# A change to a kernel

A Trainium2 kernel in raw Bass. Each change is traced through the code before it is run; then its result is given, and at the end why.

## The inputs

From the reference program:

~~~python
kernel_name = 'mk_seq_preln_d4_jaxref_r8_49b393'
~~~

The reference program's inputs, by name, type and shape:

~~~text
L0_attn_x: float32 [2, 512, 256]
L0_attn_Wq: float32 [256, 2048]
L0_attn_bq: float32 [2048]
L0_attn_Wk: float32 [256, 2048]
L0_attn_bk: float32 [2048]
L0_attn_Wv: float32 [256, 2048]
L0_attn_bv: float32 [2048]
L0_attn_Wo: float32 [2048, 256]
L0_attn_bo: float32 [256]
L0_ffn_router: float32 [256, 8]
L0_ffn_w_up_gate: float32 [8, 256, 352]
L0_ffn_w_down: float32 [8, 176, 256]
L0_ffn_shared_w_up_gate: float32 [256, 1408]
L0_ffn_shared_w_down: float32 [704, 256]
L1_attn_ln1_w: float32 [256]
L1_attn_ln1_b: float32 [256]
L1_attn_ln2_w: float32 [256]
L1_attn_ln2_b: float32 [256]
L1_attn_time_decay: float32 [256]
L1_attn_time_first: float32 [256]
L1_attn_tmk: float32 [256]
L1_attn_tmv: float32 [256]
L1_attn_tmr: float32 [256]
L1_attn_Wk: float32 [256, 256]
L1_attn_Wv: float32 [256, 256]
L1_attn_Wr: float32 [256, 256]
L1_attn_Wo: float32 [256, 256]
L1_attn_cmk: float32 [256]
L1_attn_cmr: float32 [256]
L1_attn_Wck: float32 [1024, 256]
L1_attn_Wcv: float32 [256, 1024]
L1_attn_Wcr: float32 [256, 256]
L1_ffn_wg: float32 [256, 8]
L1_ffn_fc1_w: float32 [8, 256, 1024]
L1_ffn_fc1_b: float32 [8, 1024]
L1_ffn_fc2_w: float32 [8, 1024, 256]
L1_ffn_fc2_b: float32 [8, 256]
L2_attn_norm_w: float32 [256]
L2_attn_in_proj_w: float32 [1024, 256]
L2_attn_conv_w: float32 [512, 1, 4]
L2_attn_conv_b: float32 [512]
L2_attn_x_proj_w: float32 [33, 512]
L2_attn_dt_w: float32 [512, 1]
L2_attn_dt_b: float32 [512]
L2_attn_A_log: float32 [512, 16]
L2_attn_D_param: float32 [512]
L2_attn_out_proj_w: float32 [256, 512]
L2_ffn_w_gate_up: float32 [2048, 256]
L2_ffn_w_proj: float32 [256, 1024]
L3_attn_wq: float32 [256, 256]
L3_attn_wk: float32 [256, 64]
L3_attn_wv: float32 [256, 64]
L3_attn_wo: float32 [256, 256]
L3_ffn_Wr: float32 [16, 256]
L3_ffn_bias: float32 [16]
L3_ffn_Wg: float32 [16, 256, 128]
L3_ffn_Wu: float32 [16, 256, 128]
L3_ffn_Wd: float32 [16, 128, 256]
L3_ffn_sWg: float32 [256, 128]
L3_ffn_sWu: float32 [256, 128]
L3_ffn_sWd: float32 [128, 256]
~~~

## The kernel

This version passes the check below. Parts that the changes do not touch are left out, as marked.

~~~python
from contextlib import ExitStack
import concourse.bass as bass
from concourse import mybir
import numpy as np
F32 = mybir.dt.float32
F32R = mybir.dt.float32r
BF16 = mybir.dt.bfloat16
U32 = mybir.dt.uint32
ALU = mybir.AluOpType
ACT = mybir.ActivationFunctionType
AX = mybir.AxisListType
P = 128
BATCH, SEQ, DM = 2, 512, 256
TOK = BATCH * SEQ
TT = TOK // P
KT = DM // P
ST = SEQ // P
# ... lines 18 to 35 left out
def build(nc, t, out):
    ctx = ExitStack()
    with ctx:
# ... lines 39 to 42 left out
        psum = ctx.enter_context(nc.psum_tensor("psum", [P, 8, 512], F32))
        bank = [psum[:, i, :] for i in range(8)]
# ... lines 45 to 62 left out
        ident_bf = sb("ident_bf", [P, P], BF16)
# ... lines 64 to 72 left out
        before = sb("before", [P, P], BF16)
        ones_bf = sb("ones_bf", [P, P], BF16)
# ... lines 75 to 86 left out
        s_x = sem("x_loaded")
# ... lines 88 to 90 left out
        s_var = sem("ln_variance_ready")
        s_rstd = sem("ln_rstd_ready")
        s_norm = sem("ln_tile_normalised")
# ... lines 94 to 131 left out
        s_res = sem("residual_added")
        ADDED = {"a0": 4, "m1": 8, "f1": 12, "m2": 16, "f2": 20, "a3": 24, "f3": 28}
# ... lines 134 to 153 left out
        def routing(g, w, wo_, ranks):
# ... lines 155 to 160 left out
            g.first = w.take(f"{name}_first", [P, TT, routed])
# ... lines 162 to 166 left out
            g.s_router, g.s_logits, g.s_diff, g.s_exp, g.s_chosen, g.s_count, g.s_weight = routing_sems
            g.turn = routings.next() + 1
        def gated(name, routed, shared, hidden, wo_, before_=None):
# ... lines 170 to 174 left out
            def parted(what, shape):
                at = wo_.at
                return (wo_.take(f"{name}_{what}", shape), w.take(f"{name}_{what}_high", shape, F32R),
                        nc.alloc_sbuf_tensor_at(f"{name}_{what}_low", shape, F32R, offset=at))
# ... lines 179 to 185 left out
            g.s_w, g.s_gu, g.s_silu, g.s_h, g.s_turn, g.s_hT, g.s_acc, g.s_res = gated_sems
# ... lines 187 to 199 left out
        for name, n in (("L1_attn_ln1_w", 2), ("L1_attn_ln1_b", 2), ("L1_attn_ln2_w", 2), ("L1_attn_ln2_b", 2),
# ... lines 201 to 203 left out
            ROWS_B[name] = sum(n_ for _, n_ in ROWS_B.values()), n
# ... lines 205 to 245 left out
        LOADED = {"m1": 16 * 7, "m2": 16 * 12, "a3": 16 * 16, "f3_router": 16 * 18}
# ... lines 247 to 250 left out
        s_mix = sem("m1_mix_ready")
        s_kvr_mm = sem("m1_kvr_product")
        s_kvr = sem("m1_kvr_ready")
        s_arg = sem("m1_exponent_ready")
        s_ex = sem("m1_exp_ready")
        s_y1 = sem("m1_recurrence_ready")
        s_o1_mm = sem("m1_out_product")
        s_x1 = sem("m1_mixed_ready")
# ... lines 259 to 268 left out
        ex = Gated()
        ex.name, ex.routed, ex.experts = "f1", EXPERTS1, EXPERTS1
        w, wo_ = work.fresh(), w_odd.fresh()
        routing(ex, w, wo_, 2)
# ... lines 273 to 292 left out
        ROWS_OF = ((0, 1), (1, 2), (2, 4), (4, 8))
# ... lines 294 to 459 left out
        s_high3 = sem("a3_high_part_ready")
        s_low3 = sem("a3_low_part_ready")
# ... lines 462 to 475 left out
        for c, (tile_, b) in enumerate(((0, 0), (None, 0), (0, 1), (None, 1), (1, 0), (1, 1))):
            toks = slice(b * SEQ, (b + 1) * SEQ)
            if tile_ is None:
# ... lines 479 to 538 left out
        def _(sp):
            sp.dma_start(x[:], t["L0_attn_x"].rearrange("b (j p) d -> p (b j) d", p=P)).then_inc(s_x, 16)
# ... lines 541 to 585 left out
            sp.wait_ge(ffn0.s_res, 4)
            sp.dma_start(ex.router[:], t["L1_ffn_wg"].rearrange("(k p) e -> p k e", p=P)).then_inc(ex.s_router, 16)
# ... lines 588 to 591 left out
            def load_rows(c):
                first, end = ROWS_OF[c]
                sp.dma_start(rows_in[:, first:end], slot_rows[first * CAP1:end * CAP1, :].rearrange("(e h p) d -> p e h d", p=P, h=CT)
# ... lines 595 to 605 left out
            sp.wait_ge(s_res, ADDED["m1"])
            sp.wait_ge(s_zeros, 1)
            sp.dma_start(slot_rows.rearrange("(p s) d -> p s d", p=P), taken[:, 0, 0:1, :].broadcast_to([P, 2 * TT, DM])
                         ).then_inc(s_cleared, 16)
            load_ternary(0)
            sp.dma_start(fc2_b[:], t["L1_ffn_fc2_b"].rearrange("(a e) d -> a e d", a=1).broadcast_to([P, EXPERTS1, DM])).then_inc(s_rows_b, 16)
# ... lines 612 to 640 left out
            for N in range(2 * STATE):
# ... lines 642 to 644 left out
                sp.dma_start(c_wide[N % 2][:], c_rows[n:n + 1, :].broadcast_to([P, TOK])).then_inc(s_cw[N % 2], 16)
# ... lines 646 to 690 left out
            for s, (e, b, m) in enumerate(g.steps):
                if m is not None:
                    if m >= WB:
                        sp.wait_ge(s_wh_mul, g.step0 + s - WB + 1)
                    sp.dma_start(g.share[m % WB][:], share_rows[e:e + 1, b * SEQ:(b + 1) * SEQ].broadcast_to([P, SEQ])
                                 ).then_inc(s_wb[m % WB], 16)
            for c in range(4):
                sp.wait_ge(s_res, ADDED["f3"] - 3 + c)
# ... lines 699 to 701 left out
        def _(pool):
# ... lines 703 to 714 left out
            ch.step(pool.tensor_copy(ident_bf[:], ident[:]))
            ch.step(pool.memset(ones_bf[:], 1.0))
# ... lines 717 to 720 left out
            ch.step(pool.affine_select(before[:], ones_bf[:], pattern=[[1, P]], base=0, channel_multiplier=-1,
# ... lines 722 to 726 left out
            def ln_rstd(n):
                pool.wait_ge(s_var, n + 1)
                pool.tensor_tensor(rstd[:], var_eps[:], half_neg[:], ALU.pow).then_inc(s_rstd, 1)
            def put_tokens():
                pool.wait_ge(s_cleared, 16)
                pool.wait_ge(s_norm, TT * 6)
                pool.wait_ge(ex.s_weight, ex.turn)
# ... lines 734 to 762 left out
            def spread_and_states():
                pool.wait_ge(s_norm, TT * 8)
# ... lines 765 to 785 left out
            def clear_stacks():
                pool.wait_ge(s_o5_mm, 4)
                pool.wait_ge(s_norm, TT * 9)
# ... lines 789 to 803 left out
            def clear_v():
                pool.wait_ge(s_res, ADDED["f2"])
                ch.step(pool.memset(v_all3[:], 0.0))
                ch.sync()
                pool.memset(v_all3[:, :, :, DH3:DH3 + 1], 1.0).then_inc(s_clear3, 1)
            def low_parts(g):
                for n, (value, high, low) in enumerate(to_split(g)):
                    pool.wait_ge(s_g_high, g.pieces0 + n + 1)
                    pool.tensor_tensor(low, value, high.bitcast(F32), ALU.subtract).then_inc(s_g_low, 1)
            pool.wait_ge(s_const, 1)
            ln_rstd(0)
            for n in range(1, LNS):
                ln_rstd(n)
                if n == 1:
                    low_parts(ffn0)
                if n == 5:
                    put_tokens()
                    take_outputs()
                if n == 7:
                    spread_and_states()
                if n == 8:
                    clear_stacks()
                    sum_squares()
                if n == 9:
                    clear_v()
                if n == 4:
                    pool.wait_ge(s_x1, 4)
                    pool.wait_ge(s_mix, 10)
                    for j in range(TT - 1):
                        ch.step(pool.tensor_tensor(x[:, j], x[:, j], xn[:, j], ALU.add))
                    ch.sync()
                    pool.tensor_tensor(x[:, TT - 1], x[:, TT - 1], xn[:, TT - 1], ALU.add).then_inc(s_sum, 1)
        @block.tensor
        def _(pe):
            def ln_turn(n, src, m=None):
                for b in range(BATCH):
                    for k in range(KT):
                        for j in range(ST):
                            if k == 0:
                                pe.wait_ge(s_norm, TT * n + b * ST + j + 1)
# ... lines 844 to 852 stand in the diff
                    pe.wait_ge(s_wkv0[u], 32 * i + 32)
                for k in range(KT):
                    mm = pe.matmul(bank[1][:], wkv0[u][:, 0, k, :], xnT[:, k, b * SEQ:(b + 1) * SEQ],
                                   start=(k == 0), stop=(k == KT - 1))
                mm.then_inc(s_k_mm, 1)
                pe.wait_ge(s_v, n)
                for j in range(ST):
                    for k in range(KT):
                        s0 = b * SEQ + j * P
                        mm = pe.matmul(bank[2][:, j * P:(j + 1) * P], xnT[:, k, s0:s0 + P], wkv0[u][:, 1, k, :],
                                       start=(k == 0), stop=(k == KT - 1))
                mm.then_inc(s_v_mm, 1)
            def scores(n):
                pe.wait_ge(s_q, n + 1)
                pe.wait_ge(s_k, n + 1)
                for j in (3, 2, 0, 1):
                    if j == 1 and not early(n, 1):
                        pe.wait_ge(s_pT1, n)
                    o = bank[3 + T_AT[j] // 512][:, T_AT[j] % 512:T_AT[j] % 512 + (j + 1) * P]
                    pe.matmul(o, qT[:, j * P:(j + 1) * P], kT[:, 0:(j + 1) * P], start=True, stop=False)
                    mm = pe.matmul(o[:, j * P:(j + 1) * P], ident_bf[:], mask_bf[:], start=False, stop=True)
                    if j != 2:
                        mm.then_inc(s_sc, 1)
            def turned_at(at):
                return (bank[0], bank[7], bank[5][:, 256:])[at // 512][:, at % 512:at % 512 + P]
            def turn_prob(n):
                pe.wait_ge(s_prob, n + 1)
                for i in (0, 1, 3, 2):
                    for j in range(i, ST):
                        at = S_AT[i] + (j - i) * P
                        mm = pe.transpose(turned_at(at),
                                          prob[:, T_AT[j] + i * P:T_AT[j] + (i + 1) * P], ident[:])
                    if i != 1:
                        mm.then_inc(s_pT_mm, 1)
            def attend(n, b):
                pe.wait_ge(s_v, n + 1)
# ... lines 889 to 940 left out
            def open_sums(c):
                pe.matmul(bank[c], ones_bf[0:1, :], zero_row[:], start=True, stop=True)
            def route(g, n, bias=None):
                pe.wait_ge(s_xT0, 2 * n + 2)
                pe.wait_ge(s_xT1, 2 * n + 2)
                pe.wait_ge(g.s_router, 16 * g.turn)
                for j in range(TT):
                    if bias is not None:
                        pe.matmul(bank[7][:, j * g.routed:(j + 1) * g.routed], ones_row[:], bias[:], start=True, stop=False)
                    for k in range(KT):
                        mm = pe.matmul(bank[7][:, j * g.routed:(j + 1) * g.routed], xnT[:, k, j * P:(j + 1) * P],
                                       g.router[:, k, :], start=(k == 0 and bias is None), stop=(k == KT - 1))
                mm.then_inc(g.s_logits, 1)
            def count_before(g):
                n = g.ranks * TT * g.routed
                pe.wait_ge(g.s_chosen, g.turn)
                pe.matmul(bank[7][:, 0:n], before[:], g.chosen[:, 0].rearrange("p j e -> p (j e)"), start=True, stop=False)
                pe.matmul(bank[7][:, 0:n], ones_bf[:], g.chosen[:, 1].rearrange("p j e -> p (j e)"),
                          start=False, stop=True).then_inc(g.s_count, 1)
            def wide_up(g, s):
                e, b, _ = g.steps[s]
# ... lines 962 to 969 left out
            def wide_down(g, s):
                e, b, _ = g.steps[s]
# ... lines 972 to 976 left out
            def gated_layer(g):
                steps = (g.pairs + g.single) * ST
                pe.wait_ge(g.s_weight, g.turn)
# ... lines 980 to 999 left out
                def turn(half, q, j, s):
# ... lines 1001 to 1014 left out
                def stage(what, half, q, j, back):
                    a = at(half, q, j, back)
                    if a is not None:
                        what(*a, g.steps0 + a[0] * steps + a[1] * ST + a[2])
                def step(half, q, j):
                    stage(gate_up, half, q, j, 0)
                    stage(turn, half, q, j, 1)
                    stage(down, half, q, j, 2)
                for half in range(2):
                    if half:
                        pe.wait_ge(g.s_res, 2 * g.half0 + 2)
# ... lines 1026 to 1034 left out
                        for j in range(ST):
                            step(half, g.pairs, j)
                    last, end = g.pairs + g.single - 1, g.steps0 + (half + 1) * steps
                    turn(half, last, ST - 1, end - 1)
                    down(half, last, ST - 2, end - 2)
                    down(half, last, ST - 1, end - 1)
            wt = Count()
            def turn_weights(jobs):
                for dst, blocks in jobs:
                    n = wt.next()
                    if n >= 4:
                        pe.wait_ge(s_wt, n - 3)
                    for c, src in enumerate(blocks):
                        o = bank[(0, 1, 4, 5)[n % 4]][:, c * P:(c + 1) * P]
                        if src.dtype == BF16:
                            mm = pe.matmul(o, src, ident_bf[:], start=True, stop=True)
                        else:
                            mm = pe.transpose(o, src, ident[:])
                    mm.then_inc(s_wt_mm, 1)
            def feature_major(wT, src, banks, m_n, done):
                for m in range(m_n):
                    for b in range(BATCH):
                        for k in range(KT):
                            mm = pe.matmul(bank[banks + m * BATCH + b], wT[:, k, m * P:(m + 1) * P],
                                           src[:, k, b * SEQ:(b + 1) * SEQ], start=(k == 0), stop=(k == KT - 1))
                        mm.then_inc(done, 1)
            def token_major(wT, src, banks, k_n, done):
                for j in range(TT):
                    for k in range(k_n):
                        mm = pe.matmul(bank[banks + j // 2][:, (j % 2) * DM:(j % 2 + 1) * DM], src[:, k, j * P:(j + 1) * P],
                                       wT[:, k, :], start=(k == 0), stop=(k == k_n - 1))
                    if j % 2:
                        mm.then_inc(done, 1)
            def recurrence1():
                pe.wait_ge(s_rows_b, 16 * len(ROWS_B))
                pe.wait_ge(ffn0.s_res, 4)
                pe.transpose(bank[7][:, 0:40], rows_b[:], ident[0:40, 0:40]).then_inc(s_cols_mm, 1)
# ... lines 1072 to 1078 stand in the diff
                feature_major(wT1["Wv"], xv, 4, KT, s_kvr_mm)
# ... lines 1080 to 1088 stand in the diff
                for m in range(MT):
                    for b in range(BATCH):
                        n = m * BATCH + b
                        if n >= 4:
                            pe.wait_ge(s_relu, n - 3)
                        for k in range(KT):
                            mm = pe.matmul(bank[4 + n % 4], wT1["Wck"][:, k, m * P:(m + 1) * P],
                                           ck[:, k, b * SEQ:(b + 1) * SEQ], start=(k == 0), stop=(k == KT - 1))
                        mm.then_inc(s_hid_mm, 1)
                pe.wait_ge(s_hid, MT * BATCH)
                token_major(wT1["Wcv"], hh, 4, MT, s_kv_mm)
            def experts1():
                def turn_slots(e):
                    c = (0, 1, 2, 2, 3, 3, 3, 3)[e]
                    pe.wait_ge(s_rows_in[c % 2], 16 * (c // 2) + 16)
                    if e:
                        pe.wait_ge(s_slots, e)
                    for k in range(KT):
                        for h in range(CT):
                            mm = pe.transpose(bank[4][:, k * CAP1 + h * P:k * CAP1 + (h + 1) * P],
                                              rows_in[:, e, h, k * P:(k + 1) * P], ident[:])
                    mm.then_inc(s_slots_mm, 1)
                def hidden(e):
                    pe.wait_ge(s_fc1[e % 2], FC1_0 + 16 * (e // 2) + 16)
                    pe.wait_ge(s_slots, e + 1)
                    for c in range(4):
                        if 4 * e + c >= 2:
                            pe.wait_ge(s_gelu, 4 * e + c - 1)
                        for m in range(2):
                            for k in range(KT):
                                mm = pe.matmul(bank[5 + c % 2][:, m * CAP1:(m + 1) * CAP1],
                                               fc1[e % 2][:, k, (2 * c + m) * P:(2 * c + m + 1) * P],
                                               slots[e % 2][:, k, :], start=(k == 0), stop=(k == KT - 1))
                        mm.then_inc(s_fc1_mm, 1)
                def outputs(e):
                    pe.wait_ge(s_fc2[e % 2], FC2_0 + 16 * (e // 2) + 16)
                    pe.wait_ge(s_gelu, 4 * e + 4)
                    if e >= 2:
                        pe.wait_ge(s_eo, e - 1)
                    for h in range(CT):
                        for m in range(MT):
# ... lines 1130 to 1135 stand in the diff
                    if e + 1 < EXPERTS1:
                        turn_slots(e + 1)
                    if e:
                        outputs(e - 1)
                outputs(EXPERTS1 - 1)
            def state_space2():
                pe.wait_ge(s_res, ADDED["f1"])
                pe.wait_ge(s_w1, LOADED["m2"])
                turn_weights(turns2)
                for c in range(CT2):
# ... lines 1146 to 1151 stand in the diff
                pe.wait_ge(s_xpT, 1)
                def project(m, banks, done):
                    for b in range(BATCH):
                        for k in range(KT):
                            mm = pe.matmul(bank[banks + b], inT[:, k, m * P:(m + 1) * P], xnT[:, k, b * SEQ:(b + 1) * SEQ],
                                           start=(k == 0), stop=(k == KT - 1))
                    mm.then_inc(done, 1)
                for c in range(CT2):
                    if c >= 2:
                        pe.wait_ge(s_in, c - 1)
                    project(c, 4 + 2 * (c % 2), s_in_mm)
                for c in range(CT2):
                    pe.wait_ge(s_u, c + 1)
                    for b in range(BATCH):
                        src = u2[:, c, b * SEQ:(b + 1) * SEQ]
                        pe.matmul(bank[2 + b], dtT[:, c, :], src, start=(c == 0), stop=(c == CT2 - 1))
                        mm = pe.matmul(bank[b][0:96], bcT[:, c].rearrange("p r n -> p (r n)"), src,
                                       start=(c == 0), stop=(c == CT2 - 1))
                mm.then_inc(s_ssm_mm, 1)
                def spread(N, n, c):
                    if not early(N, 1):
                        pe.wait_ge(s_scan, 2 * N + c - 1)
                    for b in range(BATCH):
                        mm = pe.matmul(bank[4 + 2 * c + b], select[:, bass.ds(n, 1), :].rearrange("p a c -> p (a c)"),
                                       bc2[:, b * SEQ:(b + 1) * SEQ], start=True, stop=True)
                    mm.then_inc(s_B_mm, 1)
                def add_state(N, c):
                    pe.wait_ge(s_hc, 2 * N + c + 1)
                    for b in range(BATCH):
                        mm = pe.matmul(bank[2 * c + b], ident[:], hc2[c][:, b, :], start=False, stop=True,
                                       skip_group_check=True)
                    mm.then_inc(s_y_mm, 1)
                pe.wait_ge(s_const, 2)
                pe.wait_ge(s_bc, 2)
                for half in range(2):
                    if half:
                        pe.wait_ge(s_y5, 2)
                        pe.wait_ge(s_sz, 2)
                    for c in range(4):
                        open_sums(c)
                    for c in range(2):
                        spread(STATE * half, 0, c)
                    with pe.Fori(0, STATE - 1) as n:
                        for c in range(2):
                            spread(STATE * half + n + 1, n + 1, c)
                            add_state(STATE * half + n, c)
                    for c in range(2):
                        add_state(STATE * half + STATE - 1, c)
                    pe.wait_ge(s_scan, 2 * STATE * (half + 1))
                    for c in range(2):
                        project(CT2 + 2 * half + c, 4 + 2 * c, s_z_mm)
                pe.wait_ge(s_y5, 4)
                token_major(outT, u2, 0, CT2, s_o5_mm)
            def ternary2():
                pe.wait_ge(s_tern, 3)
                pe.wait_ge(s_y5, 4)
                pe.wait_ge(s_sz, 4)
# ... lines 1209 to 1214 stand in the diff
                    open_sums(c)
                def gate_up(n):
                    b, m = n // MT, n % MT
                    if n >= 2:
                        pe.wait_ge(s_h6, n - 1)
                    for half in range(2):
                        for k in range(KT):
                            for part in (x_hi, x_lo):
                                mm = pe.matmul(bank[4 + 2 * (n % 2) + half], guT[:, k, (half * MT + m) * P:(half * MT + m + 1) * P],
                                               part[:, k, b * SEQ:(b + 1) * SEQ], start=(k == 0 and part is x_hi),
                                               stop=(k == KT - 1 and part is x_lo))
                    mm.then_inc(s_gu6_mm, 1)
                def down(n):
                    b, m = n // MT, n % MT
                    for part, ready in ((h_hi, s_hhi), (h_lo, s_hlo)):
                        pe.wait_ge(ready, n + 1)
                        for j in range(ST):
                            mm = pe.matmul(bank[2 * b + j // 2][:, (j % 2) * DM:(j % 2 + 1) * DM], part[n % 2][:, j * P:(j + 1) * P],
                                           prT[:, m, :], start=False, stop=True, skip_group_check=True)
                    mm.then_inc(s_down6, 1)
                for n in range(BATCH * MT + 1):
                    if n < BATCH * MT:
                        gate_up(n)
                    if n:
                        down(n - 1)
                pe.wait_ge(s_ssq, BATCH * MT)
                for j in range(TT):
# ... lines 1242 to 1248 stand in the diff
                    if n < 4:
                        pe.wait_ge(s_xT0, 9 + b)
                        pe.wait_ge(s_xT1, 9 + b)
                    else:
                        pe.wait_ge(s_low3, n - 3)
                    for k in range(KT):
                        mm = pe.matmul(bank[bank_][0:rows], wT[k], xnT[:, k, b * SEQ:(b + 1) * SEQ], start=(k == 0), stop=(k == KT - 1))
                    mm.then_inc(s_qk3_mm, 1)
                wq = [[wq3[:, k, c * P:(c + 1) * P] for k in range(KT)] for c in range(KT)]
                wk = [wk3[:, k, :] for k in range(KT)]
                project(0, wq[0], P, 0, 4)
                project(1, wk, GROUPS3 * DH3, 0, 5)
                project(2, wq[0], P, 1, 6)
                project(3, wk, GROUPS3 * DH3, 1, 7)
                project(4, wq[1], P, 0, 4)
                project(5, wq[1], P, 1, 5)
                pe.wait_ge(s_low3, 3)
                for j in range(TT):
                    for k in range(KT):
                        mm = pe.matmul(bank[6][:, j * 64:(j + 1) * 64], xnT[:, k, j * P:(j + 1) * P], wv3[:, k, :],
                                       start=(k == 0), stop=(k == KT - 1))
                mm.then_inc(s_qk3_mm, 1)
                def scores(n, i):
                    t_, heads, diagonal = MAX_JOBS3[i]
                    at, u, wide, s0 = NJ3 * n + i, n % STACKS3, P if diagonal else t_ * P, t_ * P if diagonal else 0
                    if i == 0:
                        pe.wait_ge(s_stack3[u], STACK3 * (n // STACKS3 + 1))
                    if at >= 3:
                        pe.wait_ge(s_max3, at - 2)
                    o = bank[SCORES3[at % 3]][:, 0:len(heads) * wide].rearrange("p (h c) -> p h c", h=len(heads))
                    mm = pe.matmul(o, q_stack3[u][0:96, t_ * P:(t_ + 1) * P], k_stack3[u][0:96, heads[0]:heads[-1] + 1, s0:s0 + wide],
                                   start=True, stop=not diagonal)
                    if diagonal:
                        mm = pe.matmul(o, ident_bf[:], mask_bf[:].unsqueeze(1).broadcast_to([P, len(heads), P]),
                                       start=False, stop=True)
                    mm.then_inc(s_sc3, 1)
# ... lines 1285 to 1291 left out
                def turned_scores(n, i):
                    t_, heads = JOBS3[i]
                    at, u, wide, s0 = NJ3 * n + i, n % STACKS3, (t_ + 1) * P, (ST - 1 - t_) * P
                    if i == 0:
                        pe.wait_ge(s_mrow3, n + 1)
                        if n == 0:
                            pe.wait_ge(s_low3, 6)
                    if at >= 3:
                        pe.wait_ge(s_exp3, at - 2)
                    o = bank[TURNED3[at % 3]][:, 0:len(heads) * wide].rearrange("p (h c) -> p h c", h=len(heads))
                    for h, j in enumerate(heads):
                        pe.matmul(o[:, h], k_stack3[u][:, j, s0:s0 + P], q_stack3[u][:, s0:], start=(h == 0), stop=False,
                                  skip_group_check=True)
                    pe.matmul(o[:, :, 0:P], ident_bf[:], maskT_bf[:].unsqueeze(1).broadcast_to([P, len(heads), P]),
                              start=False, stop=True, skip_group_check=True).then_inc(s_scT3, 1)
                def attend(n, s):
                    g, b = n // BATCH, n % BATCH
                    if s == 0:
                        if n == 0:
                            pe.wait_ge(s_low3, 7)
                        else:
                            pe.wait_ge(s_pvT3, n)
                        pe.wait_ge(s_exp3, NJ3 * (n + 1))
                    for j in range(REP3):
                        job = next(i for i, (t_, heads) in enumerate(JOBS3) if t_ == ST - 1 - s and j in heads)
                        wide = (ST - s) * P
                        at = PROB3[job] + JOBS3[job][1].index(j) * wide
                        mm = pe.matmul(bank[6][32 * j:32 * j + 32, s * P:], v_all3[:, b * ST + s, g, :],
                                       probT3[n % 2][:, at:at + wide], start=(s == 0), stop=(s == ST - 1), tile_position=(0, 32 * j),
                                       skip_group_check=True)
                    if s == ST - 1:
                        mm.then_inc(s_pv3, 1)
                def turn_back(n):
                    pe.wait_ge(s_pvT3, n + 1)
                    if n + 2 < UNITS3:
                        pe.wait_ge(s_mrow3, n + 3)
                    if n >= 1:
                        pe.wait_ge(s_o3, n)
# ... lines 1330 to 1335 stand in the diff
                        turn_max(0)
                for n in range(UNITS3 + 2):
                    ahead, now, done, back = n + 1 < UNITS3, n < UNITS3, 1 <= n <= UNITS3, n >= 2
                    for i in range(NJ3):
                        at = NJ3 * (n + 1) + LEAD3 + i
                        if at < NJ3 * UNITS3:
                            scores(at // NJ3, at % NJ3)
                        if ahead and i == NJ3 - 2:
                            turn_max(n + 1)
                        if now:
                            turned_scores(n, i)
                        if i == 1 and back:
                            turn_back(n - 2)
                        if i in (3, 6) and done:
                            attend(n - 1, i // 3 - 1)
                    if done:
                        attend(n - 1, 2)
                        attend(n - 1, 3)
                pe.wait_ge(s_o3, UNITS3)
                for b in range(BATCH):
                    for k in range(KT):
                        for j in range(ST):
                            mm = pe.transpose(bank[2 * b + k][:, j * P:(j + 1) * P], o3[:, b * ST + j, k * P:(k + 1) * P], ident[:])
                        mm.then_inc(s_oT3_mm, 1)
                pe.wait_ge(s_oT3, 4)
                token_major(wo3, o3T, 4, KT, s_wo3_mm)
            def experts3():
                g = ffn3
                pe.wait_ge(s_res, ADDED["a3"])
                pe.wait_ge(s_w1, LOADED["f3_router"])
# ... lines 1366 to 1371 stand in the diff
                pe.wait_ge(g.s_router, 16 * g.turn)
                for b in range(BATCH):
                    for k in range(KT):
                        mm = pe.matmul(bank[6 + b][0:EXPERTS3], g.router[:, k, :], xnT[:, k, b * SEQ:(b + 1) * SEQ],
                                       start=(k == 0), stop=(k == KT - 1))
                mm.then_inc(g.s_logits, 1)
                pe.wait_ge(s_xhi, 9)
                pe.wait_ge(s_xlo, 9)
                wide_up(g, 0)
                pe.wait_ge(s_cols, 2 + BATCH)
                for j in range(TT):
                    mm = pe.transpose(bank[3][:, j * EXPERTS3:(j + 1) * EXPERTS3], logitsT[:, j * P:(j + 1) * P],
                                      ident[0:EXPERTS3, 0:EXPERTS3])
                mm.then_inc(g.s_count, 1)
                wide_up(g, 1)
                for c in range(2):
                    open_sums(c)
                wide_down(g, 0)
                wide_up(g, 2)
                pe.wait_ge(g.s_weight, g.turn)
                for j in range(TT):
                    mm = pe.transpose(bank[2 + j // ST][0:EXPERTS3, (j % ST) * P:(j % ST + 1) * P], g.tmp[2][:, j, :], ident[:])
                mm.then_inc(s_cols_mm, 1)
                pe.wait_ge(s_cols, 3 + BATCH)
                for c in range(2, 4):
                    open_sums(c)
                wide_down(g, 1)
                for s in range(3, len(g.steps)):
# ... lines 1400 to 1411 stand in the diff
            experts1()
            state_space2()
            ternary2()
            attention3()
            experts3()
        @block.scalar
        def _(act):
            def ln_copy(m):
                for b in range(BATCH):
                    act.wait_ge(s_turn, KT * BATCH * m + KT * b + 1)
                    act.copy(xnT[:, 0, b * SEQ:(b + 1) * SEQ], bank[2 * b][:]).then_inc(s_xT0, 1)
            ln_copy(0)
            with act.Fori(0, HEADS0 // 2) as i:
                for u in range(2):
                    for b in range(BATCH):
                        n = 4 * i + 2 * u + b
                        act.wait_ge(s_v_mm, n + 1)
                        act.copy(v0[:, b], bank[2][:].rearrange("p (j d) -> p j d", j=ST)).then_inc(s_v, 1)
                        for r, j in enumerate((3, 2, 0, 1)):
                            if j != 0:
                                act.wait_ge(s_nmax, 3 * n + min(r, 2) + 1)
                            act.activation(prob[:, T_AT[j]:T_AT[j] + (j + 1) * P],
                                           bank[3 + T_AT[j] // 512][:, T_AT[j] % 512:T_AT[j] % 512 + (j + 1) * P],
                                           ACT.Exp, bias=nmax[:, j:j + 1], accum_out=rsum[:, j:j + 1]).then_inc(s_exp, 1)
                        act.wait_ge(s_pT_mm, 3 * n + 1)
                        act.copy(probT[:, 0:512], bank[0][:]).then_inc(s_pT0, 1)
            def high_parts(g, m):
                act.wait_ge(g.s_w, 16 * g.loads)
                if g.half0:
                    act.wait_ge(s_oT3_mm, 4)
                else:
                    act.wait_ge(s_wo_mm, 4)
                for value, high, low in to_split(g):
                    act.copy(high, value).then_inc(s_g_high, 1)
                ln_copy(m)
                plain = 2 * (6 if g.half0 else 2)
# ... lines 1448 to 1450 left out
            def gated_layer(g):
# ... lines 1452 to 1460 left out
                def turned(s, odd, q=None):
                    n = P if q is not None and g.single else len(g.rows) * P
# ... lines 1463 to 1466 left out
            act.wait_ge(ffn0.s_diff, ffn0.turn)
# ... lines 1468 to 1481 left out
            def recurrence1():
# ... lines 1483 to 1486 left out
                for n, dst in enumerate((kk, vv, sr)):
                    for m in range(KT):
# ... lines 1489 to 1491 left out
                        if n < 2:
                            act.copy(o, src).then_inc(s_kvr, 1)
                        else:
                            act.activation(o, src, ACT.Sigmoid).then_inc(s_kvr, 1)
                for m in range(KT):
                    for c in range(4):
                        act.wait_ge(s_arg, 4 * m + c + 1)
                        act.activation(tm[c][:], tm[c][:], ACT.Exp).then_inc(s_ex, 1)
# ... lines 1500 to 1508 left out
            def experts1():
                ln_copy(4)
                act.wait_ge(ex.s_diff, ex.turn)
                act.activation(ex.small[1][:], ex.small[0][:], ACT.Exp).then_inc(ex.s_exp, 1)
# ... lines 1513 to 1621 left out
            def experts3():
                g = ffn3
                act.wait_ge(s_res, ADDED["a3"])
# ... lines 1625 to 1635 left out
                act.wait_ge(g.s_logits, g.turn)
                for b in range(BATCH):
                    act.activation(logitsT[:, b * SEQ:(b + 1) * SEQ], bank[6 + b][0:EXPERTS3], ACT.Identity, bias=bias_col[:]).then_inc(s_cols, 1)
                for s in range(len(g.steps)):
# ... lines 1640 to 1642 left out
                    if s == 0:
                        act.wait_ge(g.s_diff, g.turn)
# ... lines 1645 to 1647 left out
        def _(dve):
# ... lines 1649 to 1651 left out
            def layernorm(n, src, dst, done=None, first=1, per=1):
                for j in range(TT):
                    if done is not None and j % 2 == 0:
                        dve.wait_ge(done, first + per * (j // 2))
                    ln_stats(src, j)
                normalise(n, src, dst)
            def normalise(n, src, dst):
# ... lines 1659 to 1662 left out
                dve.tensor_scalar(var_eps[:], meanvar[:, :, 1], LN_EPS, None, ALU.add).then_inc(s_var, 1)
                dve.wait_ge(s_rstd, n + 1)
                for j in range(TT):
                    dve.tensor_scalar(dst[:, j, :], src[:, j, :], meanvar[:, j, 0:1], rstd[:, j:j + 1],
                                      ALU.subtract, ALU.mult).then_inc(s_norm, 1)
# ... lines 1668 to 1671 left out
            dve.wait_ge(s_x, 16)
# ... lines 1673 to 1725 left out
            def add_residual(n):
                for c in range(4):
                    o = x[:, 2 * c:2 * c + 2, :]
                    dve.wait_ge(s_wo_mm, c + 1)
                    dve.tensor_tensor(o, o, bank[c][:].rearrange("p (j d) -> p j d", j=2), ALU.add).then_inc(s_res, 1)
            add_residual(0)
            def pick_two(g):
# ... lines 1733 to 1740 left out
                no = expert_no[:, 0:g.routed].unsqueeze(1).broadcast_to([P, TT, g.routed])
                for c, o in enumerate((g.first, g.second)):
                    ch.step(dve.tensor_tensor(o[:], no, g.top_f[:, :, c:c + 1].broadcast_to([P, TT, g.routed]), ALU.is_equal))
                ch.sync()
            def wide(small, g):
                return small[:].unsqueeze(2).broadcast_to([P, TT, g.routed])
            def choose(g, positions=True):
                dve.wait_ge(g.s_logits, g.turn)
# ... lines 1749 to 1752 left out
                if positions:
                    if g.ranks == 1:
                        ch.step(dve.tensor_tensor(g.chosen[:, 0], g.first[:], g.second[:], ALU.add))
                    else:
                        ch.step(dve.tensor_copy(g.chosen[:, 0, 0:TT], g.first[:]))
# ... lines 1758 to 1761 left out
                    for e in range(g.routed):
                        ins = dve.tensor_tensor_scan(g.chosen[:, 1, 1:, e], ones_bf[:, 0:n - 1], g.chosen[:, 0, 0:n - 1, e], 0.0,
# ... lines 1764 to 1770 left out
            def shares(g):
                dve.wait_ge(g.s_exp, g.turn)
# ... lines 1773 to 1777 left out
                ch.step(dve.tensor_tensor(g.tmp[0][:], g.first[:], wide(g.small[3], g), ALU.mult))
# ... lines 1779 to 1782 left out
                if g is ffn3:
                    ins.then_inc(g.s_weight, 1)
# ... lines 1785 to 1789 left out
            def wide_mul(g, s):
# ... lines 1791 to 1795 left out
                if m is not None:
# ... lines 1797 to 1810 left out
            layernorm(1, x, xn, s_res)
# ... lines 1812 to 1815 left out
            dve.wait_ge(g.s_count, g.turn)
            dve.scalar_tensor_tensor(g.weight[:, :, 0:g.routed], bank[7][:, 0:TT * g.routed].rearrange("p (j e) -> p j e", j=TT),
                                     float(CAP0), g.tmp[2][:], ALU.is_lt, ALU.mult).then_inc(g.s_weight, 1)
            dve.wait_ge(g.s_weight, g.turn)
            def gated_layer(g):
# ... lines 1821 to 1833 left out
                def low(s, odd, q=None):
                    n = P if q is not None and g.single else len(g.rows) * P
# ... lines 1836 to 1838 left out
                def end(half):
                    low(g.steps0 + (half + 1) * steps - 1, 1, g.pairs)
                    dve.wait_ge(g.s_acc, g.half0 + half + 1)
                    for c in range(2):
                        o = x[:, half * ST + 2 * c:half * ST + 2 * c + 2, :]
                        dve.tensor_tensor(o, o, bank[6 + c].rearrange("p (j d) -> p j d", j=2), ALU.add).then_inc(g.s_res, 1)
# ... lines 1845 to 1851 left out
            def mix(names, outs, dif, n):
# ... lines 1853 to 1857 left out
                for name, o in zip(names, outs):
                    for k in range(KT):
                        dve.scalar_tensor_tensor(o[:, k].rearrange("p (b s) -> p b s", b=BATCH),
                                                 dif[:, k].rearrange("p (b s) -> p b s", b=BATCH), col_b(name, k),
                                                 xp[:, k, :, 0:SEQ], ALU.mult, ALU.add).then_inc(s_mix, 1)
            def recurrence1():
# ... lines 1864 to 1866 left out
                dve.wait_ge(ffn0.s_res, 4)
                layernorm(2, x, xn)
                layernorm(3, xn, xb, s_norm, TT * 2 + 2, 2)
# ... lines 1870 to 1874 left out
                for m in range(KT):
# ... lines 1876 to 1879 left out
                    dve.wait_ge(s_kvr, 6)
# ... lines 1881 to 1883 left out
                    for b in range(BATCH):
                        ch.step(dve.tensor_tensor_scan(pp[:, b, 1:], decay[:, m:m + 1].broadcast_to([P, SEQ]), K[:, b],
# ... lines 1886 to 1895 left out
                    dve.wait_ge(s_ex, 4 * m + 4)
# ... lines 1897 to 1913 left out
                for c in range(4):
                    o = xn[:, 2 * c:2 * c + 2, :]
                    dve.wait_ge(s_o1_mm, c + 1)
                    dve.tensor_tensor(o, o, bank[c].rearrange("p (j d) -> p j d", j=2), ALU.add).then_inc(s_x1, 1)
                layernorm(4, xn, xb, s_x1)
# ... lines 1919 to 1926 left out
                for c in range(4):
# ... lines 1928 to 1931 left out
                    dve.tensor_tensor(x[:, 2 * c:2 * c + 2, :], x[:, 2 * c:2 * c + 2, :], o, ALU.add).then_inc(s_res, 1)
            def experts1():
                g = ex
                dve.memset(taken[:, 0, 0, :], 0.0).then_inc(s_zeros, 1)
                layernorm(5, x, xn, s_res, ADDED["a0"] + 1)
                ln_copy(4)
                choose(g)
                dve.wait_ge(g.s_count, g.turn)
                counts = bank[7][:, 0:2 * TT * g.routed].rearrange("p (r j e) -> p r j e", r=2, j=TT)
                for r, one_hot in enumerate((g.first, g.second)):
# ... lines 1942 to 1954 left out
                dve.tensor_scalar(slot_at[:], give_f[:].rearrange("p r j -> p (r j)"), float(NOWHERE), None, ALU.add).then_inc(g.s_weight, 1)
                dve.wait_ge(s_cleared, 16)
                dve.memset(taken[:], 0.0).then_inc(s_zeros, 1)
                def quantise(c):
                    groups = lambda a: a.rearrange("p (g c) -> p g c", c=GROUP)
                    wide_ = lambda a: a[:].unsqueeze(2).broadcast_to([P, CHUNK6 // GROUP, GROUP])
# ... lines 1961 to 1991 left out
                for e in range(EXPERTS1):
# ... lines 1993 to 1998 left out
                    dve.tensor_tensor(eo[u][:], psum[:, 2 * u:2 * u + 2, 0:DM], fc2_b[:, e:e + 1, :].broadcast_to([P, CT, DM]), ALU.add
                                      ).then_inc(s_eo, 1)
                for c in range(4):
# ... lines 2002 to 2008 left out
                    ins.then_inc(s_res, 1)
                    dve.wait_ge(s_res, ADDED["m1"] + c + 1)
# ... lines 2011 to 2014 left out
            def state_space2():
                normalise(6, x, xn)
                for j in range(TT):
                    dve.wait_ge(s_norm, TT * 6 + j + 1)
# ... lines 2019 to 2025 left out
                dve.scalar_tensor_tensor(var_eps[:], meanvar[:, :, 1], LN_EPS, meanvar[:, :, 0], ALU.add, ALU.add).then_inc(s_var, 1)
                dve.wait_ge(s_rstd, 8)
                for j in range(TT):
                    dve.tensor_scalar(xb2[:, j, :], xn[:, j, :], rstd[:, j:j + 1], None, ALU.mult).then_inc(s_norm, 1)
# ... lines 2030 to 2040 left out
                dve.tensor_copy(dtT[:], turned[:, :, 2 * STATE:2 * STATE + 1].broadcast_to([P, CT2, P])).then_inc(s_xpT, 1)
# ... lines 2042 to 2114 left out
                for c in range(4):
                    o = x[:, 2 * c:2 * c + 2, :]
                    dve.wait_ge(s_o5_mm, c + 1)
                    dve.tensor_tensor(o, o, bank[c].rearrange("p (j d) -> p j d", j=2), ALU.add).then_inc(s_res, 1)
            state_space2()
            def ternary2():
                layernorm(8, x, xn, s_res, ADDED["f1"] + 1)
# ... lines 2122 to 2140 left out
                for j in range(TT):
                    ins = dve.scalar_tensor_tensor(x[:, j, :], bank[j // 2][:, (j % 2) * DM:(j % 2 + 1) * DM], inv6[:, j:j + 1],
                                                   x[:, j, :], ALU.mult, ALU.add)
                    if j % 2:
                        ins.then_inc(s_res, 1)
            ternary2()
            def attention3():
                layernorm(9, x, xn, s_res, ADDED["m2"] + 1)
# ... lines 2149 to 2182 left out
                def outputs(n):
# ... lines 2184 to 2188 left out
                    dve.tensor_tensor(o3[:, b * ST:(b + 1) * ST, g * 32:(g + 1) * 32].rearrange("p t (j c) -> p t j c", j=REP3),
                                      o[:, :, :, 0:DH3], rinv3[:].unsqueeze(3).broadcast_to([P, ST, REP3, DH3]),
# ... lines 2191 to 2201 left out
                for c in range(4):
                    o = x[:, 2 * c:2 * c + 2, :]
                    dve.wait_ge(s_wo3_mm, c + 1)
                    dve.tensor_tensor(o, o, bank[4 + c].rearrange("p (j d) -> p j d", j=2), ALU.add).then_inc(s_res, 1)
            def experts3():
# ... lines 2207 to 2209 left out
                layernorm(10, x, xn, s_res, ADDED["f2"] + 1)
# ... lines 2211 to 2221 left out
                dve.wait_ge(g.s_count, g.turn)
# ... lines 2223 to 2235 left out
                for c in range(4):
                    dve.wait_ge(s_wdown, g.step0 + len(g.steps) - (1 if c < 2 else 0))
                    o = x[:, 2 * c:2 * c + 2, :]
                    dve.tensor_tensor(o, o, bank[c].rearrange("p (j d) -> p j d", j=2), ALU.add).then_inc(s_res, 1)
# ... lines 2240 to 2276 left out
~~~

## The check

Each version is built for the chip and then run in the instruction-level simulator with its race detector on. The run must end, and the outputs must be finite and agree with the reference within bounds. A version can fail by a data race, a semaphore race, a deadlock, NaN or inf, wrong values, a read of memory that it has not written, or a refusal by the build. The simulator fills memory that was never written with NaN and refuses most reads of bytes that still belong to an earlier tile. The race detector takes semaphore waits and drains, with what follows from them, as order. Queue order serves between TensorE's matmuls and transposes, except in the row-tile case below; on another engine it does not order a compute instruction's write after an earlier compute instruction's read, whatever the distance. It also counts as data races, when nothing orders them, two engines on one PSUM bank and 32-partition quadrant, reads included; two matmuls from different row tiles of one tiling mode into one bank and quadrant; and two Pool instructions in which different Q7 cores both read or both write the same 16 partitions, the cores being counted from each operand's start partition. A wait on an engine's compute instruction covers its earlier compute instructions. Most reads of SBUF or PSUM bytes last written under another tensor's name are refused, padding included.

## Change 1, to the kernel above

~~~diff
--- before.py
+++ after.py
@@ -844,9 +844,23 @@
                             mm = pe.transpose(bank[2 * b + k][:, j * P:(j + 1) * P],
                                               src[:, b * ST + j, k * P:(k + 1) * P], ident[:])
                         mm.then_inc(s_turn, 1)
+            def keep_busy(c, n):
+                for _ in range(n):
+                    pe.matmul(bank[c].rearrange("p (a c) -> p a c", a=ST), ident_bf[:], ones_bf[:].unsqueeze(1).broadcast_to([P, ST, P]),
+                              start=True, stop=True)
+            def busy_until_normalised(n, c, done=None, first=0, per=1):
+                for j in range(4):
+                    if done is not None:
+                        pe.wait_ge(done, first + per * (j + 1))
+                    keep_busy(c, 4)
+                pe.wait_ge(s_var, n + 1)
+                keep_busy(c, 3)
+                pe.wait_ge(s_rstd, n + 1)
             pe.wait_ge(s_const, 1)
             pe.wait_ge(s_rows, 16 * 5)
             pe.transpose(bank[7][:, 0:112], rows_a[:], ident[0:112, 0:112]).then_inc(s_cols_mm, 1)
+            pe.wait_ge(s_x, 16)
+            busy_until_normalised(0, 4)
             ln_turn(0, xn)
             def kv(n, i, u, b):
                 if b == 0:
@@ -1072,7 +1086,11 @@
                 pe.wait_ge(s_w1, LOADED["m1"])
                 turn_weights(turns1)
                 pe.wait_ge(s_wt, len(turns1))
+                busy_until_normalised(3, 6, s_norm, 2 * TT, 2)
                 ln_turn(3, xb, 2)
+                keep_busy(6, 8)
+                pe.wait_ge(s_mix, 1)
+                keep_busy(6, 2)
                 pe.wait_ge(s_mix, 2)
                 feature_major(wT1["Wk"], xk, 0, KT, s_kvr_mm)
                 pe.wait_ge(s_mix, 4)
@@ -1080,9 +1098,18 @@
                 pe.wait_ge(s_mix, 6)
                 pe.wait_ge(s_kvr, 2)
                 feature_major(wT1["Wr"], xr, 0, KT, s_kvr_mm)
+                pe.wait_ge(s_ex, 8)
+                pe.wait_ge(s_kvr, 6)
+                keep_busy(6, 80)
                 pe.wait_ge(s_y1, 2)
                 token_major(wT1["Wo"], kk, 0, KT, s_o1_mm)
+                busy_until_normalised(4, 6, s_x1)
                 ln_turn(4, xb, 3)
+                keep_busy(6, 10)
+                pe.wait_ge(s_mix, 7)
+                keep_busy(6, 4)
+                pe.wait_ge(s_mix, 8)
+                keep_busy(6, 4)
                 pe.wait_ge(s_mix, 10)
                 token_major(wT1["Wcr"], cr, 0, KT, s_cr_mm)
                 pe.wait_ge(s_mix, 8)
@@ -1130,6 +1157,8 @@
                             mm = pe.matmul(bank[2 * (e % 2) + h][:, 0:DM], hid1[e % 2][:, m, h * P:(h + 1) * P], fc2[e % 2][:, m, :],
                                            start=(m == 0), stop=(m == MT - 1))
                     mm.then_inc(s_eo_mm, 1)
+                pe.wait_ge(ex.s_weight, ex.turn)
+                keep_busy(6, 100)
                 turn_slots(0)
                 for e in range(EXPERTS1):
                     hidden(e)
@@ -1146,6 +1175,7 @@
                     mm = pe.transpose(bank[7][:, c * 64:c * 64 + 33], xp_raw[:, c * P:(c + 1) * P], ident[0:33, 0:33])
                 mm.then_inc(s_cols_mm, 1)
                 pe.wait_ge(s_wt, len(turns1) + len(turns2))
+                busy_until_normalised(7, 6, s_norm, 6 * TT, 2)
                 ln_turn(7, xb2)
                 pe.wait_ge(s_xT0, 8)
                 pe.wait_ge(s_xT1, 8)
@@ -1209,6 +1239,7 @@
                 pe.wait_ge(s_res, ADDED["m2"])
                 turn_weights(turns6)
                 pe.wait_ge(s_wt, len(turns1) + len(turns2) + len(turns6))
+                busy_until_normalised(8, 6)
                 ln_turn(8, xn)
                 pe.wait_ge(s_xlo, 5)
                 for c in range(4):
@@ -1242,7 +1273,7 @@
                     mm = pe.matmul(bank[4][:, j:j + 1], sumsq[:, j * P:(j + 1) * P], ones_col[:], start=True, stop=True)
                 mm.then_inc(s_ssq_mm, 1)
             def attention3():
-                pe.wait_ge(s_res, ADDED["f2"])
+                busy_until_normalised(9, 6, s_res, ADDED["f2"] - 4)
                 ln_turn(9, xn)
                 pe.wait_ge(s_w1, LOADED["a3"])
                 def project(n, wT, rows, b, bank_):
@@ -1330,6 +1361,7 @@
                     for j in range(ST):
                         mm = pe.transpose(bank[7][:, j * P:(j + 1) * P], pvT3[:, j * P:(j + 1) * P], ident[:])
                     mm.then_inc(s_back3, 1)
+                keep_busy(7, 24)
                 for at in range(NJ3 + LEAD3):
                     scores(at // NJ3, at % NJ3)
                     if at == NJ3 + LEAD3 - 2:
@@ -1366,6 +1398,7 @@
                 for k in range(KT):
                     mm = pe.transpose(bank[7][:, k * 16:(k + 1) * 16], wr_raw[:, k * P:(k + 1) * P], ident[0:16, 0:16])
                 mm.then_inc(s_cols_mm, 1)
+                busy_until_normalised(10, 0, s_res, ADDED["a3"] - 4)
                 ln_turn(10, xn)
                 pe.wait_ge(s_xT0, 12)
                 pe.wait_ge(s_xT1, 12)
@@ -1400,12 +1433,14 @@
                     wide_up(g, s)
                     wide_down(g, s - 1)
                 wide_down(g, len(g.steps) - 1)
+            busy_until_normalised(1, 4, s_res)
             ln_turn(1, xn)
             pe.wait_ge(ffn0.s_w, 16 * 12)
             route(ffn0, 1)
             count_before(ffn0)
             gated_layer(ffn0)
             recurrence1()
+            busy_until_normalised(5, 0, s_res, ADDED["m1"] - 4)
             ln_turn(5, xn)
             route(ex, 2)
             count_before(ex)
~~~

### Trace

1. Hunks in order.
 - H1 adds `keep_busy(c, n)`, which is n full-bank matmuls of `ident_bf` by `ones_bf` into `bank[c]`. It also adds `busy_until_normalised`, which waits on `done`, `s_var` and `s_rstd`. Layer norm 0 uses bank 4.
 - H2: norm 3 on bank 6 with `s_norm`, then filler around `s_mix` 1.
 - H3: waits `s_ex` 8 and `s_kvr` 6, 80 fillers on bank 6, norm 4 with `s_x1`, then filler around `s_mix` 7 and 8.
 - H4: wait `ex.s_weight`, 100 fillers on bank 6.
 - H5: norm 7, bank 6.
 - H6: norm 8, bank 6.
 - H7: norm 9, bank 6, replacing the wait on `s_res` 20.
 - H8: `keep_busy(7, 24)` in `attention3`.
 - H9: norm 10, bank 0.
 - H10: norm 1 on bank 4 and norm 5 on bank 0.

2. Is the filler legal? `bank[c]` is [128, 512] fp32, viewed as 4 x 128, which is one bank. The moving operand is `ones_bf` broadcast to [128, 4, 128], 512 columns in bf16, and the stationary operand is [128, 128] bf16. Both start at partition 0. The Trainium skill allows 512 fp32 columns per bank and per matmul. Every filler has `start=True`, so it overwrites the whole bank. Any bank holding data that is still needed, or that another engine is still reading, is therefore at risk.

3. Are `ident_bf` and `ones_bf` written first? Pool writes them by `pool.tensor_copy(ident_bf[:], ident[:])` and `pool.memset(ones_bf[:], 1.0)`. PE's first filler follows `pe.wait_ge(s_const, 1)`. The line that increments `s_const` is left out, so this stays unproved.

4. Can the new waits hang? `ln_turn(n)` already waits for `s_norm` at TT*n + 1 = 8n + 1. DVE gives that only after `dve.wait_ge(s_rstd, n + 1)`, which Pool gives only after `s_var` reaches n + 1. The two waits in `busy_until_normalised` are thus implied by what follows.
 - Norm 3: `s_norm` 18, 20, 22, 24, all from norm 2, whose values are 17 to 24.
 - Norm 7: 50 to 56, from norm 6.
 - Norm 4: `s_x1` 1 to 4.
 - Norms 1, 5, 9, 10: `s_res` 1–4, 5–8, 17–20, 21–24, matching `ADDED`. No cycle arises.

5. Norms 0 and 1, bank 4. At the start bank 4 is unused. At norm 1, bank 4 last held attention scores. PE's `s_prob` wait follows the exponentials that read it, and `s_res` ≥ 1 is later still. The projection lines are partly left out, but `add_residual` reads banks 0–3 only.

6. H2, bank 6. The previous reader is DVE's `bank[6 + c]` in `end(half)`, closed by `pe.wait_ge(ffn0.s_res, 4)` at the head of `recurrence1`. `turn_weights` uses banks 0, 1, 4, 5. The next writer is `feature_major(wT1["Wv"], xv, 4, ...)` on the same engine.

7. H3. Could the 80 fillers hit bank 6 while ScalarE copies the V product out of it? The `s_kvr` increments run kk 1–2, vv 3–4, sr 5–6, so 6 covers the copies. `s_ex` reaches 8 after two rounds of four, and DVE needs only PE products issued before that wait. Later fillers meet no reader: the `s_hid_mm` loop writes bank 6 at n = 2, after them in PE order.

8. Norm 5, bank 0. `s_res` 5 comes from c = 0 of the final addition, which consumes the `Wcr` product of bank 0. The intermediate lines are left out, but that addition depends on bank 0's value, so its reader is done.

9. H4. `ex.s_weight` at `ex.turn` comes from DVE's `slot_at` line, which needs `s_count` from `count_before(ex)`, issued earlier. Bank 6 held the `Wcv` product, consumed by `s_res` 8. Next is `hidden` with `bank[5 + c % 2]`, on PE.

10. H5 and H6. Before norm 7 PE has waited `s_gelu` 32 and `s_res` 12, so bank 6 is idle. Before norm 8 it has waited `s_sz` 4, `s_y5` 4 and `s_res` 16, which cover the z products of banks 6 and 7.

11. H7. Is the removed `s_res` 20 wait lost? The trip j = 3 waits 16 + 4 = 20, so it stays ahead of `ln_turn(9)`. The first filler needs only 17. Bank 6 last held a gate product, finished before `down` could pass `s_hhi` and `s_hlo`. DVE's additions read banks 0–3.

12. H8, bank 7. Before it PE issues `project(0, ..., 4)`, `project(1, ..., 5)`, `project(2, ..., 6)`, `project(3, wk, GROUPS3 * DH3, 1, 7)`, then projects 4 and 5 into banks 4 and 5, then the value product into bank 6. Who empties bank 7, and has PE waited for that?
 - `project(n)` for n ≥ 4 runs `pe.wait_ge(s_low3, n - 3)`: n = 4 waits 1 before rewriting bank 4, n = 5 waits 2 before rewriting bank 5.
 - The value product runs `pe.wait_ge(s_low3, 3)` before rewriting bank 6.
 - So count i + 1 marks product i as split. Bank 7, product 3, is free at count 4.
 - The later waits agree: 6 in `turned_scores`, after all six projections, and 7 in `attend`, after the values.

13. Does anything close that gap before `keep_busy(7, 24)`? The intervening printed lines are the definitions of `scores`, `turned_scores`, `attend` and `turn_back`; their waits do not execute until they are called. The filler precedes the first `scores(...)`. PE has seen `s_low3` at 3 only. Lines 1285 to 1291 are left out; they lie between two nested definitions, where `turn_max` is missing.

14. The splitter's lines are also left out, but product 3 in bank 7 must be read by ScalarE or VectorE, since DMA and GpSimd cannot reach PSUM. The filler rewrites all 128 partitions of bank 7, including `[0:rows]`. The Trainium skill's PSUM page states that a TensorE write against a ScalarE or VectorE access on one bank and quadrant at the same time is a collision, and that hardware does not arbitrate it. `start=True` can also replace the keys by ones. PE queue order orders only the project's write before the filler, not the other engine's read.

15. H9: norm 10 on bank 0 follows `s_oT3` 4, and the residual reads `bank[4 + c]`, so bank 0 is free.

16. Ranking: step 12 is the one access with no closing wait; the unproved constant in step 3 is weaker, since early PE work already uses `ident`. A wrong value could follow from the same overwrite, but the unordered access should be met first. The forecast is a data race on PSUM bank 7 between the filler matmuls and the split of key product 3.

Verdict before the run: it fails with a data race (chance of passing: 9 in 100).

### Result

The version failed with a data race.

~~~text
PsumBankConflict: PSUM bank conflict (core 0): PE WRITE(psum) and the earlier DVE READ(psum) both use PSUM bank 7, partitions 0-31, and nothing orders them: the earlier instruction is DVE instruction #1463 and engine PE is only synchronized with DVE instructions through #1462.
Prior Instruction I-10194 : DVE TensorScalarPtr wait:S[a3_high_part_ready]>=4 out=[dt.float32r@a3_k_low_258_set+512:[[1024, 64], [1, 512]]] in=[dt.float32@psum_set+3584:[[4096, 64], [1, 512]], 1, dt.float32@a3_k_high_257_set+512:[[1024, 64], [1, 512]]] op0=AluOpType.mult reverse0=False op1=AluOpType.subtract reverse1=False apply_transpose=False is_tensor_scalar_addr=False is_scalar_tensor_tensor=True is_tensor_tensor_scan=False negate_second_output=False  update:S[a3_low_part_ready]++1
Current Instruction I-4591 :  PE Matmult out=[dt.float32@psum_set+3584:[[4096, 128], [1, 512]]] in=[dt.bfloat16@ones_bf_60_set:[[128, 128], [0, 4], [1, 128]], dt.bfloat16@ident_bf_50_set:[[128, 128], [1, 128]]] start_tensor_calc=True stop_tensor_calc=True tile_size=(128, 128) tile_position=(0, 0) 
~~~

## Trying a fix

Steps 12 to 14 found it. Message: DVE #1463, raising `a3_low_part_ready` (`s_low3`), reads product 3 in bank 7; PE is synchronised through #1462, its count 3. The repair needs count 4 before `keep_busy(7, 24)`; waiting there delays no earlier product. No other printed filler shows the slip.

~~~diff
--- before.py
+++ after.py
@@ -1362,4 +1362,5 @@
                         mm = pe.transpose(bank[7][:, j * P:(j + 1) * P], pvT3[:, j * P:(j + 1) * P], ident[:])
                     mm.then_inc(s_back3, 1)
+                pe.wait_ge(s_low3, 4)
                 keep_busy(7, 24)
                 for at in range(NJ3 + LEAD3):
~~~

Count 4 comes from the very instruction in the message, which itself waited for `s_high3` at 4, so both likely readers of bank 7 are closed. Product 3 was issued long before, so no cycle arises. The later `s_low3` waits for 6 and 7 stay valid. What remains is a hidden reader of bank 7 or a second fault at norm 10 on bank 0, where step 15 finds the bank free. Chance of passing: 92 in 100.

The patched version passed the check.

The run confirms that count 4 of `s_low3` closes the conflict, and that no further fault shows in the simulator; the patched version was not run on a chip. The patch cures the fault and keeps all 24 fillers, but gives up their overlap with the split of product 3. Raising `pe.wait_ge(s_low3, 3)` to 4 before the value product would also serve, holding that product back too. Norm 10's fillers passed only together with the rest.

## Why change 1 failed

The deciding rule is in the check: a TensorE write and a VectorE read in one bank and quadrant count as a data race when nothing orders them; by the Trainium skill's PSUM page the two at the same time collide, with no arbitration. Before the change, no printed matmul wrote bank 7 between the key product and the first `scores(...)`.

On a chip the two accesses could collide, and the keys could be overwritten (not run).

The trace in hindsight. Steps 12 and 13 decided it, and they hold: a count one short, and no further wait executed between the value product and the filler. The message confirms the inference of steps 12 and 14 about the left-out splitter, as far as the DVE read goes; a ScalarE read of the same product stays likely. The patched version's pass settles for the simulator the doubt of step 3 about `ident_bf` and `ones_bf`, and the remaining fillers. Steps 3, 5, 8 and 11 rested partly on left-out lines, as did the reading of the splitter in step 12.

To carry over. When filler matmuls are put into a PSUM bank, find the last product written there and check that every reader of it on another engine is already ordered before the filler, by a wait on that reader or on something that follows from it. A semaphore count one short leaves the last reader open.
